# A change to a kernel

A Trainium2 kernel in raw Bass. Each change is traced through the code before it is run; then its result is given, and at the end why.

## The inputs

From the reference program:

~~~python
kernel_name = 'mk_seq_preln_d4_jaxref_r8_07a5ff'
~~~

The reference program's inputs, by name, type and shape:

~~~text
L0_attn_x: float32 [16, 256, 128]
L0_attn_Wqkv: float32 [384, 128]
L0_attn_Wproj: float32 [128, 128]
L0_attn_bproj: float32 [128]
L0_ffn_w_gate: int32 [384, 128]
L0_ffn_w_up: int32 [384, 128]
L0_ffn_w_down: int32 [128, 384]
L1_attn_Wqkv: float32 [128, 384]
L1_attn_bqkv: float32 [384]
L1_attn_Wout: float32 [128, 128]
L1_attn_bout: float32 [128]
L1_ffn_router_w: float32 [16, 128]
L1_ffn_correction_bias: float32 [16]
L1_ffn_gate_w: float32 [16, 128, 32]
L1_ffn_up_w: float32 [16, 128, 32]
L1_ffn_down_w: float32 [16, 32, 128]
L1_ffn_shared_gate_w: float32 [256, 128]
L1_ffn_shared_up_w: float32 [256, 128]
L1_ffn_shared_down_w: float32 [128, 256]
L2_attn_in_proj_w: float32 [128, 128]
L2_attn_conv_w: float32 [128, 1, 4]
L2_attn_conv_b: float32 [128]
L2_attn_W_q: float32 [128, 128]
L2_attn_W_k: float32 [128, 128]
L2_attn_W_v: float32 [128, 128]
L2_attn_W_alpha: float32 [128, 128]
L2_attn_b_alpha: float32 [128]
L2_attn_W_beta: float32 [128, 128]
L2_attn_b_beta: float32 [128]
L2_attn_out_proj_w: float32 [128, 128]
L2_ffn_W1: float32 [512, 128]
L2_ffn_b1: float32 [512]
L2_ffn_W2: float32 [128, 512]
L2_ffn_b2: float32 [128]
L3_attn_Wr: float32 [128, 2]
L3_attn_br: float32 [2]
L3_attn_step_bias: float32 [3]
L3_attn_ln1_g: float32 [128]
L3_attn_ln1_b: float32 [128]
L3_attn_ln2_g: float32 [128]
L3_attn_ln2_b: float32 [128]
L3_attn_ls1: float32 [128]
L3_attn_ls2: float32 [128]
L3_attn_Wqkv: float32 [128, 384]
L3_attn_Wout: float32 [128, 128]
L3_attn_Wgate: float32 [128, 128]
L3_attn_Win_ssm: float32 [128, 256]
L3_attn_conv_w: float32 [128, 1, 4]
L3_attn_conv_b: float32 [128]
L3_attn_Wout_ssm: float32 [128, 128]
L3_attn_Wg: float32 [128, 8]
L3_attn_W1: float32 [8, 128, 256]
L3_attn_W2: float32 [8, 256, 128]
L3_attn_W3: float32 [8, 128, 256]
L3_ffn_router_kernel_DE: float32 [128, 8]
L3_ffn_kernel_gating_EDF: float32 [8, 128, 256]
L3_ffn_kernel_up_EDF: float32 [8, 128, 256]
L3_ffn_kernel_down_EFD: float32 [8, 256, 128]
~~~

## The kernel

This version passes the check below. Parts that the changes do not touch are left out, as marked.

~~~python
from contextlib import ExitStack
import numpy as np
import concourse.bass as bass
from concourse import mybir
F32 = mybir.dt.float32
F32R = mybir.dt.float32r
BF16 = mybir.dt.bfloat16
I32 = mybir.dt.int32
ALU = mybir.AluOpType
ACT = mybir.ActivationFunctionType
AX = mybir.AxisListType
P = 128
BATCH, T, C = 16, 256, 128
TILES = BATCH * T // P
BLK = 512
NBLK = BATCH * T // BLK
H, HD = 16, 8
# ... lines 18 to 20 left out
PACK = {
    "l0": [("wq", 128), ("wkv", 256), ("wproj", 128), ("bproj", 128)],
    "l1a": [("wq", 512), ("wk", 512), ("wv", 128), ("wout", 128), ("bq", 4), ("bk", 4), ("bv", 128), ("bout", 128)],
    "l1f": [("router", 16), ("bias", 16), ("gate", 768), ("up", 768), ("down", 768)],
    "l2a": [("win", 128), ("cw", 4), ("cb", 1), ("w5", 640), ("ba", 128), ("bb", 128), ("wout", 128)],
    "l2f": [("w1", 512), ("w2", 512), ("b1", 4), ("b2", 128)],
    "l3a": [("wr", 2), ("br", 2), ("sb", 3), ("g1", 1), ("be1", 1), ("g2", 1), ("be2", 1), ("ls1", 128), ("ls2", 128),
            ("wq", 512), ("wk", 512), ("wv", 128), ("wout", 128), ("wgate", 128), ("win", 256), ("cw", 4), ("cb", 1),
            ("wssm", 128), ("wg", 8)],
# ... lines 30 to 37 stand in the diff
class Signal:
    def __init__(self, sem, per, base):
        self.sem, self.per, self.base = sem, per, base
    def at(self, it, k=None):
        return self.base + it * self.per + (self.per if k is None else k)
def begun(it):
    return not isinstance(it, int) or it > 0
# ... lines 45 to 53 left out
class Kernel:
    def __init__(self, nc, ctx, dram):
# ... lines 56 to 58 left out
        self.phases = []
        self.ps = ctx.enter_context(nc.psum_tensor("ps", [P, 8, 512], F32))
        self.X = self.sb("X", [P, TILES, C])
        self.XT = self.sb("XT", [P, TILES * P])
        self.w, self.wload = {}, {}
# ... lines 64 to 70 stand in the diff
        at = 4096
        for name in ("l0", "l1a", "l1f"):
            self.alloc_pack(name, self.region[:, at:at + width[name]])
            at += width[name]
        self.wl0f = self.region[:, at:at + INTS]
        assert at + INTS <= self.region.shape[1]
# ... lines 77 to 84 stand in the diff
        self.vare = self.sb("vare", [P, 4])
        self.rstd = self.sb("rstd", [P, 4])
        self.xn = self.sb("xn", [P, 4, C])
        self.logits = self.sb("logits", [P, TILES, 16])
        self.combine = self.sb("combine", [P, TILES, 16])
        self.small = self.sb("small", [P, 512])
        self.arrive = {n: self.sem("arrive_" + n) for n in
                       ("x", "const", "mask", "l0", "wint", "l1a", "l1f", "l2a", "l2f", "l3a", "l3m", "l3f")}
# ... lines 93 to 95 left out
    def sb(self, name, shape, dt=F32):
        return self.ctx.enter_context(self.nc.sbuf_tensor(name, shape, dt))
# ... lines 98 to 100 left out
    def signals(self, blocks, **per):
        found = {}
        for name, n in per.items():
            if name not in self.events:
                self.events[name] = [self.sem(name), 1 if name in PRIMED else 0]
            sem, base = self.events[name]
            found[name] = Signal(sem, n, base)
            self.events[name][1] = base + n * blocks
        return found
    def alloc_pack(self, name, ap):
        at, views = 0, {}
# ... lines 112 to 116 left out
    def carve(self, *shapes, base=None):
        out, at = [], 0
        base = self.scr if base is None else base
        for s in shapes:
            n = int(np.prod(s))
            v = base[:, at:at + n]
            if len(s) == 2:
                v = v.rearrange("p (a b) -> p a b", b=s[1])
            elif len(s) == 3:
                v = v.rearrange("p (a b c) -> p a b c", b=s[1], c=s[2])
            elif len(s) == 4:
                v = v.rearrange("p (a b c d) -> p a b c d", b=s[1], c=s[2], d=s[3])
            out.append(v)
            at += n
        assert at <= base.shape[1], (at, base.shape)
        return out
# ... lines 133 to 146 left out
class Norm:
    def __init__(self, k, tiles, bank, router=None, tail_t=None, scale=None, shift=None, src=None):
        self.k, self.J, self.bank, self.router, self.tail_t = k, tiles, bank, router, tail_t
        self.scale, self.shift, self.src = scale, shift, src
# ... lines 151 to 177 left out
    def pool(self, pool, it):
# ... lines 179 to 184 left out
        if self.router is not None:
            pool.wait_ge(self.e["xt_ready"].sem, self.e["xt_ready"].at(it))
            k.step(pool)
            pool.tensor_copy(k.XT[:, bass.ts(it, self.J * P)], self.tail_t).then_inc(self.e["kept"].sem, 1)
# ... lines 189 to 196 left out
    def pe_route(self, pe, it):
        k = self.k
        pe.wait_ge(self.e["xt_ready"].sem, self.e["xt_ready"].at(it))
        if begun(it):
            pe.wait_ge(self.e["logits_read"].sem, self.e["logits_read"].at(it - 1))
# ... lines 202 to 206 left out
    def act(self, act, it):
# ... lines 208 to 210 left out
        if self.router is not None:
# ... lines 212 to 215 left out
            dst = self.tail_t
        else:
            dst = k.XT[:, bass.ts(it, self.J * P)]
        if self.scale is None:
            act.activation(dst, src, ACT.Copy).then_inc(self.e["xt_ready"].sem, 1)
        else:
            act.activation(dst, src, ACT.Identity, bias=self.shift, scale=self.scale).then_inc(self.e["xt_ready"].sem, 1)
    def act_route(self, act, it):
# ... lines 224 to 228 left out
        ins.then_inc(self.e["logits_read"].sem, 1)
def phase_setup(k):
    nc = k.nc
    ln = Norm(k, 4, 0)
    def sp(sp):
        for name in ("const", "l0"):
            sp.dma_start(k.wload[name], k.dram[name]).then_inc(k.arrive[name], 16)
        sp.dma_start(k.X[:, :, :], k.dram["x"]).then_inc(k.arrive["x"], 16)
        sp.dma_start(k.wint, k.dram["wint"]).then_inc(k.arrive["wint"], 16)
        sp.dma_start(k.mpack[:, :], k.dram["mask"]).then_inc(k.arrive["mask"], 16)
# ... lines 239 to 247 left out
        pool.tensor_copy(k.wl0f, k.wint)
        pool.drain()
        pool.tensor_scalar(k.wl0f, k.wl0f, 1.0 / 127.0, None, ALU.mult)
        pool.drain()
    def dve(dve):
# ... lines 253 to 259 stand in the diff
        pe.wait_ge(k.arrive["const"], 16)
        over(pe, NBLK, lambda it: ln.pe(pe, it))
    k.add_phase(sp=sp, pool=pool, dve=dve, act=act, pe=pe)
def phase_linear_attention(k):
    nc, ps, w, cst = k.nc, k.ps, k.w["l0"], k.w["const"]
    e = k.signals(NBLK, xs_ready=1, q_ready=1, kv_ready=1, neg_ready=2, exp_ready=2, phi_ready=1, v_ready=1,
                  prod_ready=1, bd_ready=1, out_ready=1, norm_ready=1, proj_ready=1, proj_read=1)
    ln = Norm(k, 4, 7)
    xs, qneg, kneg, phq, phk, vb, bd, ksb, rden, oT, tmp = k.carve(
# ... lines 269 to 273 left out
    def pool(pool):
        pool.memset(vb[:, :, 128:129], 1.0)
        def body(it):
# ... lines 277 to 279 left out
            pool.tensor_copy(xs, k.XT[:, bass.ts(it, BLK)]).then_inc(e["xs_ready"].sem, 1)
            ln.pool(pool, it)
        over(pool, NBLK, body)
    def pe(pe):
        pe.wait_ge(k.arrive["l0"], 16)
        def body(it, late):
            if begun(it):
                pe.wait_ge(e["phi_ready"].sem, e["phi_ready"].at(it - 1))
            pe.matmul(ps[:, 0, :], w["wq"], k.XT[:, bass.ts(it, BLK)], start=True, stop=True).then_inc(e["q_ready"].sem, 1)
            pe.wait_ge(e["xs_ready"].sem, e["xs_ready"].at(it))
# ... lines 290 to 315 left out
    def act(act):
        def body(it, late):
            for n, t in enumerate((qneg, kneg)):
                act.wait_ge(e["neg_ready"].sem, e["neg_ready"].at(it, n + 1))
                act.activation(t, t, ACT.Exp).then_inc(e["exp_ready"].sem, 1)
# ... lines 321 to 325 left out
            act.activation(vb[:, :, 0:128].rearrange("p (b t) c -> p b t c", b=2), kpart(128),
                           ACT.Copy).then_inc(e["v_ready"].sem, 1)
        over_late(act, NBLK, body, lambda it: ln.act(act, it))
    def dve(dve):
        dve.wait_ge(k.arrive["l0"], 16)
        def body(it):
# ... lines 332 to 356 left out
            dve.tensor_tensor(oT, ps[:, 4, :], rden, ALU.mult).then_inc(e["norm_ready"].sem, 1)
# ... lines 358 to 368 left out
def phase_ffn(k, w, chunks, per_y, func=ACT.Silu, b1=None, comb_t=None, routed=0, comb=None, finish=None, ln=None,
              pre=None, store=None):
    nc, ps = k.nc, k.ps
# ... lines 372 to 376 left out
    sil, hT, acc, hu, tmp = k.carve((2, 512), (2, 512), (4, 128), (512,), (4, 128))
    gate, up, down = w
    def pe(pe):
        if pre:
            pre(pe)
        def gu(it, c):
# ... lines 383 to 399 left out
            if c < routed:
                pe.matmul(ps[:, 6, :], k.w["const"]["sel16"][0:16, c * P:(c + 1) * P],
                          comb_t[0:16, bass.ts(it, BLK)], start=True, stop=True).then_inc(e["spread"].sem, 1)
# ... lines 403 to 425 left out
        def late(it):
            if ln:
                ln.pe(pe, it)
                if ln.router is not None:
                    ln.pe_route(pe, it)
        over_late(pe, NBLK, body, late)
    def act(act):
        def one(it, c):
# ... lines 434 to 441 left out
            else:
# ... lines 443 to 447 left out
                act.activation(hT[:, c % 2, :], ps[:, 2 * (c % 2), :], func, bias=b1[:, c:c + 1]).then_inc(e["h_ready"].sem, 1)
# ... lines 449 to 454 left out
        def late(it):
            if ln:
                ln.act(act, it)
                if ln.router is not None:
                    ln.act_route(act, it)
# ... lines 460 to 527 left out
def spread_last(ap, m):
    return ap.rearrange("p (n a) -> p n a", a=1).broadcast_to([P, ap.shape[1], m])
def phase_route_groups(k, comb_t):
    nc, ps, cst, w = k.nc, k.ps, k.w["const"], k.w["l1f"]
    e = k.signals(1, bounded=1, score_exp=1, combined=1)
    t = k.signals(NBLK, staged=1, comb_turned=1, comb_kept=1)
    expn, score, sb, eq, picked, sel, top, gs, g1, g2, geq, stage = k.carve(
        (32, 16), (32, 16), (32, 16), (32, 16), (32, 16), (32, 16), (256,), (32, 4), (32, 4), (32, 4), (32, 4), (4, 16))
    def act(act):
        act.wait_ge(e["bounded"].sem, e["bounded"].at(0))
        act.activation(expn, expn, ACT.Exp, scale=-1.0).then_inc(e["score_exp"].sem, 1)
        def body(it):
            act.wait_ge(t["comb_turned"].sem, t["comb_turned"].at(it))
            act.activation(comb_t[0:16, bass.ts(it, BLK)], ps[0:16, 0, :], ACT.Copy).then_inc(t["comb_kept"].sem, 1)
# ... lines 542 to 552 left out
    def pool(pool):
        pool.wait_ge(e["combined"].sem, e["combined"].at(0))
        def body(it):
# ... lines 556 to 558 left out
            pool.tensor_copy(stage, k.combine[:, bass.ts(it, 4), :]).then_inc(t["staged"].sem, 1)
# ... lines 560 to 568 left out
        dve.tensor_tensor(sb, score, row4(w["bias"], TILES), ALU.add)
# ... lines 570 to 603 left out
def phase_route_two(k, renormalise):
    cst = k.w["const"]
    e = k.signals(1, shifted=1, prob_exp=1)
    v, p, eq, picked, sel, top, pair = k.carve((32, 8), (32, 8), (32, 8), (32, 8), (32, 8), (128,), (2, 32))
# ... lines 608 to 610 left out
    def act(act):
        act.wait_ge(e["shifted"].sem, e["shifted"].at(0))
        act.activation(v, v, ACT.Exp).then_inc(e["prob_exp"].sem, 1)
        if soft:
            act.wait_ge(s["gap_ready"].sem, s["gap_ready"].at(0))
            act.activation(pair[:, 0, :], pair[:, 0, :], ACT.Exp).then_inc(s["gap_exp"].sem, 1)
    def dve(dve):
        dve.tensor_reduce(top[:, 0:TILES], k.logits[:, :, 0:8], AX.X, ALU.max)
        dve.drain()
        dve.tensor_tensor(v, k.logits[:, :, 0:8], spread_last(top[:, 0:TILES], 8),
                          ALU.subtract).then_inc(e["shifted"].sem, 1)
# ... lines 622 to 633 left out
        if soft:
            dve.tensor_reduce(pair[:, 1, :], v, AX.X, ALU.max)
            dve.drain()
            dve.tensor_tensor(pair[:, 0, :], pair[:, 1, :], pair[:, 0, :], ALU.subtract).then_inc(s["gap_ready"].sem, 1)
# ... lines 638 to 650 left out
        else:
            dve.tensor_tensor(sel, sel, picked, ALU.add)
            dve.drain()
            dve.tensor_tensor(sel, sel, p, ALU.mult)
            dve.drain()
            dve.tensor_reduce(top[:, 0:TILES], sel, AX.X, ALU.add)
# ... lines 657 to 659 left out
            dve.reciprocal(top[:, TILES:2 * TILES], top[:, 0:TILES])
            dve.drain()
            dve.tensor_tensor(k.combine[:, :, 0:8], sel, spread_last(top[:, TILES:2 * TILES], 8), ALU.mult)
    k.add_phase(act=act, dve=dve)
def over_staged(eng, n, body, late, stages):
    body(0, lambda stage: None)
    with eng.Fori(1, n) as it:
        body(it, lambda stage: late(it - 1, stage))
    for stage in range(stages):
# ... lines 669 to 692 stand in the diff
            pool.drain()
            pool.tensor_scalar(bm[:, 0:4], w["bq"], cst["isl"][:, 0:1], None, ALU.mult)
            pool.tensor_scalar(bm[:, 4:8], w["bk"], cst["isl"][:, 1:2], None, ALU.mult)
        else:
            pool.memset(bm, 0.0)
        pool.drain().then_inc(k.ready[name], 1)
        def body(it, late):
            if begun(it):
                pool.wait_ge(e["proj_in"].sem, e["proj_in"].at(it - 1))
            k.step(pool)
            pool.tensor_copy(xs, k.XT[:, bass.ts(it, 256)]).then_inc(e["xs_ready"].sem, 1)
            late(0)
        over_staged(pool, BATCH, body, lambda it, stage: ln.pool(pool, it), 1)
    def pe(pe):
# ... lines 707 to 794 stand in the diff
                for t in range(2):
                    ins = pe.transpose(ps[:, 7, t * P:(t + 1) * P], O[:, t, :], cst["ident"])
                ins.then_inc(e["heads_turned"].sem, 1)
            if stage == 2:
                pe.wait_ge(e["oT_kept"].sem, e["oT_kept"].at(it))
                for t in range(2):
                    ins = pe.matmul(ps[:, 7, 256 + t * P:256 + (t + 1) * P], oT[:, t * P:(t + 1) * P], w["wout"],
                                    start=True, stop=True)
                ins.then_inc(e["proj_ready"].sem, 1)
            if stage == 3:
                pe.wait_ge(e["proj_read"].sem, e["proj_read"].at(it))
                ln.pe(pe, it)
            if stage == 4:
                ln.pe_route(pe, it)
# ... lines 809 to 830 stand in the diff
                act.wait_ge(e["heads_turned"].sem, e["heads_turned"].at(it))
                act.activation(oT, ps[:, 7, 0:256], ACT.Copy).then_inc(e["oT_kept"].sem, 1)
            if stage == 1:
                ln.act(act, it)
            if stage == 2:
                ln.act_route(act, it)
        over_staged(act, BATCH, body, late, 3)
    def dve(dve):
# ... lines 839 to 899 stand in the diff
    for n in range(1, 4):
        dve.drain()
        dve.scalar_tensor_tensor(c[:, :, n:T], x[:, :, 0:T - n], cw[:, 3 - n:4 - n], c[:, :, n:T], ALU.mult, ALU.add)
    dve.drain()
def two(ap):
    return ap.rearrange("p (s t) -> p s t", s=2)
def phase_delta_inputs(k, qkv, alpha, beta):
    nc, ps, w = k.nc, k.ps, k.w["l2a"]
    e = k.signals(NBLK, xp_ready=1, conv_ready=1, conv_gate=1, xc_ready=1, five_ready=1, gates_ready=1,
                  gates_kept=1, squares=1, norms_ready=1, inverse_norms=1, five_read=1)
    c, sg, xc, gz, sq, n2, rn, ab = k.carve(
# ... lines 911 to 934 left out
        def late(it):
            act.wait_ge(e["five_ready"].sem, e["five_ready"].at(it))
            act.activation(sq, ps[:, 1:5, 0:256], ACT.Square).then_inc(e["squares"].sem, 1)
            act.wait_ge(e["gates_ready"].sem, e["gates_ready"].at(it))
            act.activation(gz, gz, ACT.Sigmoid).then_inc(e["gates_kept"].sem, 1)
# ... lines 940 to 956 left out
        def late(it):
            dve.wait_ge(e["five_ready"].sem, e["five_ready"].at(it))
            dve.tensor_tensor(gz[:, 1], tiles4(ps[:, 5, :]), row4(w["bb"]), ALU.add)
            dve.wait_ge(e["squares"].sem, e["squares"].at(it))
            dve.tensor_tensor(gz[:, 0], ps[:, 1:5, 384:512], row4(w["ba"]), ALU.add).then_inc(e["gates_ready"].sem, 1)
            dve.tensor_reduce(n2.rearrange("p a b -> p (a b)"), sq.rearrange("p a (b d) -> p (a b) d", d=64), AX.X, ALU.add)
            dve.drain()
            dve.tensor_scalar(n2, n2, 1e-24, None, ALU.max).then_inc(e["norms_ready"].sem, 1)
            dve.wait_ge(e["gates_kept"].sem, e["gates_kept"].at(it))
            dve.tensor_reduce(ab, gz.rearrange("p a j (h d) -> p (a j h) d", d=64), AX.X, ALU.add)
            dve.drain()
            dve.tensor_scalar(alpha[:, bass.ts(it, 4), :], ab[:, 0:8].rearrange("p (j h) -> p j h", h=2), 1.0 / 64, None,
                              ALU.mult)
            dve.tensor_scalar(beta[:, bass.ts(it, 4), :], ab[:, 8:16].rearrange("p (j h) -> p j h", h=2), 1.0 / 64, None,
                              ALU.mult)
            dve.tensor_scalar(ab[:, 8:16], ab[:, 8:16], 1.0 / 64, None, ALU.mult)
            dve.drain()
            dve.wait_ge(e["inverse_norms"].sem, e["inverse_norms"].at(it))
            for j in range(4):
                t = it * 4 + j
                dve.tensor_tensor(qkv[:, t, 0:256].rearrange("p (b d) -> p b d", d=64),
                                  ps[:, 1 + j, 0:256].rearrange("p (b d) -> p b d", d=64), spread_last(rn[:, j, :], 64),
                                  ALU.mult)
                ins = dve.tensor_tensor(qkv[:, t, 256:384].rearrange("p (b d) -> p b d", d=64),
                                        ps[:, 1 + j, 256:384].rearrange("p (b d) -> p b d", d=64),
                                        spread_last(ab[:, 8 + 2 * j:10 + 2 * j], 64), ALU.mult)
            ins.then_inc(e["five_read"].sem, 1)
            dve.drain()
        over_late(dve, NBLK, body, late)
    k.add_phase(pe=pe, act=act, pool=pool, dve=dve)
def phase_decays(k, alpha, la, gam):
    ps, cst = k.ps, k.w["const"]
# ... lines 989 to 996 left out
    def pe(pe):
# ... lines 998 to 1000 left out
        pe.matmul(ps[:, 0, 64:128], cst["gt"], flat, start=True, stop=True).then_inc(e["log_sums"].sem, 1)
    k.add_phase(dve=dve, act=act, pe=pe)
def phase_delta_rule(k, qkv, beta, la, gam):
    nc, ps, cst, w = k.nc, k.ps, k.w["const"], k.w["l2a"]
# ... lines 1005 to 1009 left out
    ln = Norm(k, 4, 7)
# ... lines 1011 to 1013 left out
    at = [0]
# ... lines 1015 to 1025 left out
    U, S, R, QS, O, oT, tmp = more(4, 128), more(2, 128), more(2, 128), more(2, 128), more(4, 128), more(512,), more(4, 128)
    bv, wk = nat[:, :, 3, :], None
# ... lines 1028 to 1033 left out
    def pool(pool):
        def body(it):
# ... lines 1036 to 1040 left out
            heads = lambda ap: ap.rearrange("p t (h d) -> p t h d", d=64)
# ... lines 1042 to 1056 left out
            pool.tensor_tensor(ratio, ratio, row4(cst["upinc"], 8), ALU.mult).then_inc(e["ratio_ready"].sem, 1)
# ... lines 1058 to 1138 left out
    def act(act):
        def body(it, late):
            act.wait_ge(e["qk_turned"].sem, e["qk_turned"].at(it))
            act.activation(kqT.rearrange("p t n c -> p t (n c)"), ps[:, 0:4, 0:384], ACT.Copy).then_inc(e["qk_kept"].sem, 1)
# ... lines 1143 to 1145 left out
            act.activation(ratio.rearrange("p (t h) c -> p h t c", h=2),
                           ps[:, 4:6, :].rearrange("p h (t c) -> p h t c", c=P), ACT.Exp).then_inc(e["ratio_exp"].sem, 1)
            late()
            act.wait_ge(e["u0_ready"].sem, e["u0_ready"].at(it))
            act.activation(U.rearrange("p (b c) d -> p c b d", c=2)[:, 0], tiles4(ps[:, 0, 0:256]),
                           ACT.Copy).then_inc(e["u0_kept"].sem, 1)
            act.wait_ge(e["u1_ready"].sem, e["u1_ready"].at(it))
            act.activation(U.rearrange("p (b c) d -> p c b d", c=2)[:, 1], tiles4(ps[:, 3, 0:256]),
                           ACT.Copy).then_inc(e["u1_kept"].sem, 1)
            act.wait_ge(e["o_turned"].sem, e["o_turned"].at(it))
            act.activation(oT, ps[:, 5, :], ACT.Copy).then_inc(e["oT_kept"].sem, 1)
        over_late(act, NBLK, body, lambda it: ln.act(act, it))
    def dve(dve):
        def body(it):
# ... lines 1160 to 1181 left out
                        dve.tensor_tensor(Xm[:, us, :], row4(cst["ident"]), T1[:, us, :], ALU.subtract)
                        ins = dve.tensor_tensor(XTm[:, us, :], row4(cst["ident"]), tiles4(ps[:, 3 * hf + 2, :]), ALU.subtract)
# ... lines 1184 to 1190 left out
            dve.tensor_tensor(S, tiles4(ps[:, 1, 0:256]), row4(cst["bd64"], 2), ALU.mult).then_inc(e["s_kept"].sem, 1)
# ... lines 1192 to 1199 left out
            dve.tensor_tensor(R, bv.rearrange("p (b c) d -> p c b d", c=2)[:, 1], R, ALU.subtract).then_inc(e["rhs_ready"].sem, 1)
# ... lines 1201 to 1213 left out
def phase_ternary(k, names):
    ps, cst, w = k.ps, k.w["const"], k.w["l2f"]
# ... lines 1216 to 1245 left out
def phase_mix_inputs(k, xp, ssm, gate, wsum, rest):
    nc, ps, w, cst = k.nc, k.ps, k.w["l3a"], k.w["const"]
    e = k.signals(NBLK, xs_ready=1, xz_ready=1, nat_in=1, z_gate=1, g_gate=1, r_biased=1, r_kept=1,
                  conv_ready=1, conv_gate=1, ssm_in=1, ssm_out=1, ssm_read=1, gg_used=1)
    xs, c, sg, zg, u, gg, r, al, hl, tm = k.carve(
        (512,), (512,), (512,), (512,), (512,), (4, 128), (4, 4), (4, 1), (3, 4), (4, 4))
    def pool(pool):
        def body(it):
# ... lines 1254 to 1256 left out
            pool.tensor_copy(xs, k.XT[:, bass.ts(it, BLK)]).then_inc(e["xs_ready"].sem, 1)
        over(pool, NBLK, body)
    def pe(pe):
        def body(it, late):
# ... lines 1261 to 1266 left out
            pe.wait_ge(e["xs_ready"].sem, e["xs_ready"].at(it))
# ... lines 1268 to 1272 left out
        def late(it):
            pe.wait_ge(e["ssm_in"].sem, e["ssm_in"].at(it))
            for j in range(4):
                ins = pe.matmul(ps[:, 4, j * P:(j + 1) * P], u[:, j * P:(j + 1) * P], w["wssm"], start=True, stop=True)
            ins.then_inc(e["ssm_out"].sem, 1)
# ... lines 1278 to 1300 left out
            dve.tensor_tensor(r[:, :, 1:4], tm[:, :, 1:2].broadcast_to([P, 4, 3]), row4(w["sb"]), ALU.add)
# ... lines 1302 to 1327 left out
        def late(it):
            dve.wait_ge(e["ssm_out"].sem, e["ssm_out"].at(it))
            for j in range(4):
                ins = dve.tensor_scalar(ssm[:, it * 4 + j, :], ps[:, 4, j * P:(j + 1) * P],
                                        rest[:, bass.ds(it * 4 + j, 1)], None, ALU.mult)
            ins.then_inc(e["ssm_read"].sem, 1)
        over_late(dve, NBLK, body, late)
    k.add_phase(pe=pe, act=act, pool=pool, dve=dve)
def eight_layers(nc, dram):
    with ExitStack() as ctx:
        k = Kernel(nc, ctx, dram)
        region = lambda at, n: k.region[:, at:at + n * TILES].rearrange("p (t c) -> p t c", t=TILES)
        X = k.X
        phase_setup(k)
        phase_linear_attention(k)
        def add_y(bias=None):
# ... lines 1344 to 1356 left out
        def add_attention(dve, it, y, tmp, e):
            dve.tensor_tensor(tmp, y, row4(k.w["l1a"]["bout"], 2), ALU.add).then_inc(e["proj_read"].sem, 1)
# ... lines 1359 to 1362 left out
        tail_t = k.sb("tail_t", [P, 256])
# ... lines 1364 to 1370 left out
        heads = lambda at: k.small[:, at:at + 64].rearrange("p (t h) -> p t h", h=2)
# ... lines 1372 to 1381 left out
        phase_ffn(k, (w["w1"], None, w["w2"]), 4, 4, func=ACT.Gelu, b1=w["b1"], finish=add_y(w["b2"]), ln=None,
                  store=lambda e: load_experts)
# ... lines 1384 to 1386 left out
        def blend(dve, it, y, tmp, e):
            tl = bass.ts(it, 2)
            dve.tensor_tensor(tmp, y, gate[:, tl, :], ALU.mult).then_inc(e["proj_read"].sem, 1)
# ... lines 1390 to 1400 left out
        def halted(dve, it, acc, tmp, e):
            dve.tensor_tensor(acc, acc, row4(w["ls2"]), ALU.mult)
            dve.drain()
            dve.tensor_tensor(acc, acc, xp[:, bass.ts(it, 4), :], ALU.add)
            dve.drain()
            for j in range(4):
                dve.scalar_tensor_tensor(X[:, it * 4 + j, :], acc[:, j, :], k.small[:, bass.ds(320 + it * 4 + j, 1)],
                                         X[:, it * 4 + j, :], ALU.mult, ALU.add)
            dve.drain()
        m = k.w["l3m"]
        f = k.w["l3f"]
        def experts_here(pe):
            pe.wait_ge(k.arrive["l3m"], 16)
# ... lines 1414 to 1423 stand in the diff
            dve.tensor_tensor(xb, xb, acc, ALU.add)
            dve.drain()
        def store(e):
            def sp(sp):
                def body(it):
                    sp.wait_ge(e["rows_done"].sem, e["rows_done"].at(it))
                    sp.dma_start(dram["out"][:, bass.ts(it, 4), :], X[:, bass.ts(it, 4), :]).then_inc(k.stored, 16)
# ... lines 1431 to 1433 left out
        phase_ffn(k, (f["gate"], f["up"], f["down"]), 16, 2, comb=k.combine, finish=last, ln=None, store=store)
# ... lines 1435 to 1453 left out
    ln = Norm(k, 4, 7, scale=w["g1"], shift=w["be1"], src=lambda t: xp[:, t, :])
# ... lines 1455 to 1493 left out
def heads_four(w):
    m = w.reshape(w.shape[0], 4, 4, 1, HD)
    return np.broadcast_to(m, (w.shape[0], 4, 4, 4, HD)).reshape(w.shape[0], 512)
def heads_four_bias(b):
    return np.broadcast_to(b.reshape(4, 4, 1, HD), (4, 4, 4, HD)).reshape(4, P).T
def constants():
    f = np.float32
    i, j = np.arange(P)[:, None], np.arange(P)[None, :]
    c = {"ident": i == j, "low": i >= j, "upinc": i <= j, "gt": i > j}
    c["lvl"] = np.concatenate([(i // (2 * n) == j // (2 * n)) & (i % (2 * n) >= n) & (j % (2 * n) < n)
                               for n in (1, 2, 4, 8, 16, 32, 64)], 1)
    c["bd8"] = i // 8 == j // 8
    c["bd64"] = i // 64 == j // 64
    c["isl"] = np.stack([(np.arange(P) % 32) // 8 >= 2, ((np.arange(P) % 32) // 8) % 2 == 1], 1)
    c["code16"] = rows(16 - np.arange(16))
# ... lines 1509 to 1521 stand in the diff
    g = lambda n: a[n]
    w = {}
    qkv = g("L0_attn_Wqkv").T
    w["l0"] = dict(wq=qkv[:, 0:128], wkv=qkv[:, 128:384], wproj=g("L0_attn_Wproj").T, bproj=rows(g("L0_attn_bproj")))
    qkv, b = g("L1_attn_Wqkv"), g("L1_attn_bqkv")
    w["l1a"] = dict(wq=heads_four(qkv[:, 0:128]), wk=heads_four(qkv[:, 128:256]), wv=qkv[:, 256:384],
                    wout=g("L1_attn_Wout"), bq=heads_four_bias(b[0:128]), bk=heads_four_bias(b[128:256]),
                    bv=rows(b[256:384]), bout=rows(g("L1_attn_bout")))
    flat = lambda m: m.transpose(1, 0, 2).reshape(P, -1)
    w["l1f"] = dict(router=g("L1_ffn_router_w").T, bias=rows(g("L1_ffn_correction_bias")),
                    gate=np.concatenate([flat(g("L1_ffn_gate_w")), g("L1_ffn_shared_gate_w").T], 1),
                    up=np.concatenate([flat(g("L1_ffn_up_w")), g("L1_ffn_shared_up_w").T], 1),
                    down=np.concatenate([chunked(g("L1_ffn_down_w").reshape(512, P)),
# ... lines 1535 to 1543 left out
    w["l3a"] = dict(wr=g(n + "Wr"), br=rows(g(n + "br")), sb=rows(g(n + "step_bias")),
# ... lines 1545 to 1547 left out
                    wq=heads_four(qkv[:, 0:128]), wk=heads_four(qkv[:, 128:256]), wv=qkv[:, 256:384],
# ... lines 1549 to 1574 left out
~~~

## The check

Each version is built for the chip and then run in the instruction-level simulator with its race detector on. The run must end, and the outputs must be finite and agree with the reference within bounds. A version can fail by a data race, a semaphore race, a deadlock, NaN or inf, wrong values, a read of memory that it has not written, or a refusal by the build. The simulator fills memory that was never written with NaN and refuses most reads of bytes that still belong to an earlier tile.

## Change 1, to the kernel above

~~~diff
--- before.py
+++ after.py
@@ -30,8 +30,8 @@
     "l3m": [("gate", 2048), ("up", 2048), ("down", 2048)],
     "l3f": [("router", 8), ("gate", 2048), ("up", 2048), ("down", 2048)],
     "const": [("ident", 128), ("low", 128), ("upinc", 128), ("gt", 128), ("lvl", 7 * 128), ("bd8", 128), ("bd64", 128),
-              ("isl", 2), ("code16", 16), ("code4", 4), ("sel16", 512), ("selm", 512)],
-    "maskc": [("i100", 128), ("mnat", 512), ("mtr", 512)],
+              ("isl", 2), ("code16", 16), ("code4", 4), ("sel16", 512)],
+    "maskc": [("i100", 128), ("mnat", 512)],
 }
 INTS = 3 * 384
 PRIMED = ("kept", "logits_ready", "logits_read", "five_read")
@@ -64,7 +64,7 @@
         self.region = self.sb("region", [P, TILES * 384])
         self.scr = self.sb("scr", [P, 5888])
         self.scr2 = self.sb("scr2", [P, 9728])
-        self.scr_r = self.sb("scr_r", [P, 4368], F32R)
+        self.scr_r = self.sb("scr_r", [P, 7680], F32R)
         width = {n: sum(c for _, c in PACK[n]) for n in PACK}
         for name in ("const", "l2a", "l2f", "l3a"):
             self.alloc_pack(name, self.sb("w_" + name, [P, width[name]])[:, :])
@@ -77,8 +77,7 @@
         self.wint = self.region[:, 0:INTS].bitcast(I32)
         self.alloc_pack("l3m", self.scr2[:, 0:width["l3m"]])
         self.alloc_pack("l3f", self.region[:, 4096:4096 + width["l3f"]])
-        self.mpack = self.sb("w_mask", [P, 1152], BF16)
-        self.selr = self.sb("selr", [P, 512], F32R)
+        self.mpack = self.sb("w_mask", [P, 640], BF16)
         self.neghalf = self.sb("neghalf", [P, 64])
         self.stats = self.sb("stats", [P, 4, 6])
         self.mv = self.sb("mv", [P, 4, 2])
@@ -253,7 +252,6 @@
         dve.wait_ge(k.arrive["x"], 16)
         over(dve, NBLK, lambda it: ln.dve(dve, it))
         dve.wait_ge(k.arrive["const"], 16)
-        dve.tensor_copy(k.selr[:, :], k.w["const"]["selm"])
     def act(act):
         over(act, NBLK, lambda it: ln.act(act, it))
     def pe(pe):
@@ -669,24 +667,22 @@
         late(n - 1, stage)
 def phase_attention(k, name, w, biased, causal, finish, ln):
     nc, ps, cst = k.nc, k.ps, k.w["const"]
-    e = k.signals(BATCH, xs_ready=1, proj_in=2, half_ready=8, qk_split=1, values_in=1, nat_ready=8, max_ready=8,
-                  max_turned=8, max_kept=8, tr_ready=8, prob_ready=8, av_done=8, heads_ready=1, heads_turned=1,
+    e = k.signals(BATCH, xs_ready=1, proj_in=5, half_ready=9, split_ready=5, nat_ready=8, max_ready=8, prob_ready=8,
+                  prob_turned=8, high_ready=8, low_ready=8, av_done=8, rden_ready=1, heads_ready=1, heads_turned=1,
                   oT_kept=1, proj_ready=1, proj_read=1)
-    VW = HD + 1
-    xs, V, Pt, O, rden, oT, nf, bm, tmp, zero = k.carve(
-        (256,), (2, H * VW), (2, 2, 512), (2, 128), (2, H), (256,), (2, 2), (8,), (2, 128), (8,))
-    qa, ka, th, mT, nm = k.carve((4, 256), (4, 256), (8, 256), (128,), (2, 2, 2), base=k.scr_r)
-    i100 = k.mpack[:, 0:128]
-    mnat, mtr = k.mpack[:, 128:640], k.mpack[:, 640:1152]
+    xs, O, both, rden, sums, oT, nf, bm, tmp, zero = k.carve(
+        (256,), (2, 128), (2 * H, HD), (2 * H,), (2, H), (256,), (2, 2, 2), (8,), (2, 128), (8,),
+        base=k.scr)
+    Pn, = k.carve((2, 2, 512), base=k.scr2[:, 6144:8192])
+    qa, ka, th, V, Pt = k.carve((4, 256), (4, 256), (4, 256), (2, H, 2 * HD), (2, 2, 1024), base=k.scr_r)
+    Pt = Pt.rearrange("p b s (a c) -> p b s a c", a=2)
+    i100, mnat = k.mpack[:, 0:128], k.mpack[:, 128:640]
+    values_ps = ps[:, 5, 0:256]
     def proj(n):
         return ps[:, n // 2, (n % 2) * 256:(n % 2) * 256 + 256]
-    def head(u, a):
-        return u // 2, 2 * (u % 2) + a
     def pool(pool):
         pool.wait_ge(k.arrive[name], 16)
         pool.memset(zero, 0.0)
-        pool.memset(mT.bitcast(F32), 0.0)
-        pool.memset(V.rearrange("p t (h d) -> p (t h) d", d=VW)[:, :, HD:VW], 1.0)
         pool.tensor_scalar(w["wq"], w["wq"], float(HD) ** -0.5, None, ALU.mult)
         if biased:
             pool.tensor_scalar(w["bq"], w["bq"], float(HD) ** -0.5, None, ALU.mult)
@@ -707,88 +703,82 @@
         pe.wait_ge(k.ready[name], 1)
         pe.wait_ge(k.arrive["mask"], 16)
         pe.wait_ge(k.arrive["l1f"], 16)
-        def scores_nat(it, u):
-            if u:
-                pe.wait_ge(e["max_ready"].sem, e["max_ready"].at(it, u))
-            g = u // 2
+        def scores(it, u):
+            g, b = u // 2, 2 * (u % 2)
             for qt in range(2):
                 for a in range(2):
-                    r = slice(32 * head(u, a)[1], 32 * head(u, a)[1] + 32)
-                    ins = pe.matmul(ps[:, a, qt * 256:(qt + 1) * 256], qa[r, g, qt * P:(qt + 1) * P], ka[r, g, :],
+                    r = slice(64 * (u % 2) + 32 * a, 64 * (u % 2) + 32 * a + 32)
+                    ins = pe.matmul(ps[:, b + a, qt * 256:(qt + 1) * 256], qa[r, g, qt * P:(qt + 1) * P], ka[r, g, :],
                                     start=True, stop=not causal)
                 if causal:
                     for a in range(2):
-                        ins = pe.matmul(ps[:, a, qt * 256:(qt + 1) * 256], i100, mnat[:, qt * 256:(qt + 1) * 256],
+                        ins = pe.matmul(ps[:, b + a, qt * 256:(qt + 1) * 256], i100, mnat[:, qt * 256:(qt + 1) * 256],
                                         start=False, stop=True)
             ins.then_inc(e["nat_ready"].sem, 1)
-        def scores_tr(it, u):
-            if u >= 2:
-                pe.wait_ge(e["prob_ready"].sem, e["prob_ready"].at(it, u - 1))
-            g, b = u // 2, 2 + 2 * (u % 2)
-            for kt in range(2):
-                for a in range(2):
-                    r = slice(32 * head(u, a)[1], 32 * head(u, a)[1] + 32)
-                    pe.matmul(ps[:, b + a, kt * 256:(kt + 1) * 256], ka[r, g, kt * P:(kt + 1) * P], qa[r, g, :],
-                              start=True, stop=False)
-                for a in range(2):
+        def turn(u):
+            for a in range(2):
+                for kt in range(2):
                     for qt in range(2):
-                        sel = k.selr[:, (2 * qt + a) * P:(2 * qt + a + 1) * P]
-                        last = qt == 1 and not causal
-                        ins = pe.matmul(ps[:, b + a, kt * 256 + qt * P:kt * 256 + (qt + 1) * P], sel, mT,
-                                        start=False, stop=last)
-                    if causal:
-                        ins = pe.matmul(ps[:, b + a, kt * 256:(kt + 1) * 256], i100, mtr[:, kt * 256:(kt + 1) * 256],
-                                        start=False, stop=True)
-            ins.then_inc(e["tr_ready"].sem, 1)
+                        at = kt * 256 + qt * P
+                        ins = pe.transpose(ps[:, 4 + a, at:at + P], Pn[:, u % 2, a, qt * 256 + kt * P:qt * 256 + (kt + 1) * P],
+                                           cst["ident"])
+            ins.then_inc(e["prob_turned"].sem, 1)
         def values(it, u):
-            pe.wait_ge(e["prob_ready"].sem, e["prob_ready"].at(it, u + 1))
+            pe.wait_ge(e["low_ready"].sem, e["low_ready"].at(it, u + 1))
             for a in range(2):
-                g, j = head(u, a)
-                h = 4 * g + j
+                h = 2 * u + a
                 for qt in range(2):
-                    for kt in range(2):
-                        at = kt * 256 + qt * P
-                        ins = pe.matmul(ps[:, 6, (qt * H + h) * VW:(qt * H + h + 1) * VW], Pt[:, u % 2, a, at:at + P],
-                                        V[:, kt, h * VW:(h + 1) * VW], start=(kt == 0), stop=(kt == 1))
+                    for s in range(2):
+                        for kt in range(2):
+                            at = kt * 256 + qt * P
+                            ins = pe.matmul(ps[:, 6, (qt * H + h) * 16:(qt * H + h + 1) * 16],
+                                            Pt[:, u % 2, s, a, at:at + P], V[:, kt, h, :],
+                                            start=(s == 0 and kt == 0), stop=(s == 1 and kt == 1))
             ins.then_inc(e["av_done"].sem, 1)
         def body(it, late):
-            if begun(it):
-                pe.wait_ge(e["max_ready"].sem, e["max_ready"].at(it - 1))
+            x = k.XT[:, bass.ts(it, 256)]
+            if begun(it):
                 pe.wait_ge(e["prob_ready"].sem, e["prob_ready"].at(it - 1, 7))
-            x = k.XT[:, bass.ts(it, 256)]
             for n in range(8):
-                wn = (w["wq"] if n < 4 else w["wk"])[:, (n % 4) * P:(n % 4 + 1) * P]
+                if n == 4 and begun(it):
+                    pe.wait_ge(e["prob_ready"].sem, e["prob_ready"].at(it - 1))
+                wn = (w["wq"] if n % 2 == 0 else w["wk"])[:, (n // 2) * P:(n // 2 + 1) * P]
                 ins = pe.matmul(proj(n), wn, x, start=True, stop=True)
-                if n == 3:
+                if n % 2:
                     ins.then_inc(e["proj_in"].sem, 1)
             late(0)
             pe.wait_ge(e["xs_ready"].sem, e["xs_ready"].at(it))
             for t in range(2):
-                ins = pe.matmul(ps[:, 4, t * P:(t + 1) * P], xs[:, t * P:(t + 1) * P], w["wv"], start=True, stop=True)
+                ins = pe.matmul(values_ps[:, t * P:(t + 1) * P], xs[:, t * P:(t + 1) * P], w["wv"], start=True,
+                                stop=not biased)
+                if biased:
+                    ins = pe.matmul(values_ps[:, t * P:(t + 1) * P], cst["upinc"][0:1, :], w["bv"][0:1, :], start=False,
+                                    stop=True)
             ins.then_inc(e["proj_in"].sem, 1)
-            pe.wait_ge(e["qk_split"].sem, e["qk_split"].at(it))
-            scores_nat(it, 0)
+            pe.wait_ge(e["split_ready"].sem, e["split_ready"].at(it, 2))
+            scores(it, 0)
+            pe.wait_ge(e["split_ready"].sem, e["split_ready"].at(it, 4))
+            scores(it, 1)
             late(1)
-            pe.wait_ge(e["values_in"].sem, e["values_in"].at(it))
             for u in range(8):
-                pe.wait_ge(e["max_ready"].sem, e["max_ready"].at(it, u + 1))
-                pe.transpose(ps[0:8, 6, 384:512], nm.rearrange("p q s a -> p (q s a)").bitcast(F32),
-                             cst["ident"]).then_inc(e["max_turned"].sem, 1)
-                if u < 7:
-                    scores_nat(it, u + 1)
-                pe.wait_ge(e["max_kept"].sem, e["max_kept"].at(it, u + 1))
+                pe.wait_ge(e["prob_ready"].sem, e["prob_ready"].at(it, u + 1))
+                if u < 6:
+                    scores(it, u + 2)
+                if u == 0:
+                    pe.wait_ge(e["split_ready"].sem, e["split_ready"].at(it))
+                else:
+                    pe.wait_ge(e["low_ready"].sem, e["low_ready"].at(it, u))
+                turn(u)
                 if u:
                     values(it, u - 1)
-                scores_tr(it, u)
                 if u == 1:
                     late(2)
                 if u == 4:
                     late(3)
-                if u == 5:
+                if u == 6:
                     late(4)
         def late(it, stage):
             if stage == 0:
-                pe.wait_ge(e["prob_ready"].sem, e["prob_ready"].at(it))
                 values(it, 7)
             if stage == 1:
                 pe.wait_ge(e["heads_ready"].sem, e["heads_ready"].at(it))
@@ -809,22 +799,46 @@
         over_staged(pe, BATCH, body, late, 5)
     def act(act):
         act.wait_ge(k.ready[name], 1)
+        def exponentials(it, u):
+            act.wait_ge(e["max_ready"].sem, e["max_ready"].at(it, u + 1))
+            if u >= 2:
+                act.wait_ge(e["prob_turned"].sem, e["prob_turned"].at(it, u - 1))
+            for a in range(2):
+                for qt in range(2):
+                    h = 2 * u + a
+                    ins = act.activation(Pn[:, u % 2, a, qt * 256:(qt + 1) * 256],
+                                         ps[:, 2 * (u % 2) + a, qt * 256:(qt + 1) * 256], ACT.Exp,
+                                         bias=nf[:, u % 2, qt, a:a + 1], accum_out=sums[:, qt, h:h + 1])
+            ins.then_inc(e["prob_ready"].sem, 1)
         def body(it, late):
             for n in range(8):
-                if n % 4 == 0:
-                    act.wait_ge(e["proj_in"].sem, e["proj_in"].at(it, 1 + n // 4))
-                act.activation(th[:, n, :], proj(n), ACT.Identity, bias=bm[:, n:n + 1],
-                               scale=cst["isl"][:, n // 4:n // 4 + 1]).then_inc(e["half_ready"].sem, 1)
-            late(0)
+                if n % 2 == 0:
+                    act.wait_ge(e["proj_in"].sem, e["proj_in"].at(it, n // 2 + 1))
+                    if n >= 4:
+                        act.wait_ge(e["split_ready"].sem, e["split_ready"].at(it, n // 2 - 1))
+                side = 4 * (n % 2) + n // 2
+                act.activation(th[:, n % 4, :], proj(n), ACT.Identity, bias=bm[:, side:side + 1],
+                               scale=cst["isl"][:, n % 2:n % 2 + 1]).then_inc(e["half_ready"].sem, 1)
+            act.wait_ge(e["proj_in"].sem, e["proj_in"].at(it))
+            if begun(it):
+                act.wait_ge(e["av_done"].sem, e["av_done"].at(it - 1))
+            act.activation(V[:, :, :, 0:HD], values_ps.rearrange("p (t h d) -> p t h d", t=2, d=HD),
+                           ACT.Copy).then_inc(e["half_ready"].sem, 1)
+            if begun(it):
+                act.wait_ge(e["rden_ready"].sem, e["rden_ready"].at(it - 1))
+            exponentials(it, 0)
             for u in range(8):
-                act.wait_ge(e["tr_ready"].sem, e["tr_ready"].at(it, u + 1))
+                if u < 7:
+                    exponentials(it, u + 1)
+                if u == 0:
+                    late(0)
+                act.wait_ge(e["prob_turned"].sem, e["prob_turned"].at(it, u + 1))
                 if u >= 2:
                     act.wait_ge(e["av_done"].sem, e["av_done"].at(it, u - 1))
-                b = 2 + 2 * (u % 2)
-                act.activation(Pt[:, u % 2, :, :], ps[:, b:b + 2, :], ACT.Exp).then_inc(e["prob_ready"].sem, 1)
+                act.activation(Pt[:, u % 2, 0, :, :], ps[:, 4:6, :], ACT.Copy).then_inc(e["high_ready"].sem, 1)
                 if u == 5:
                     late(1)
-                if u == 6:
+                if u == 7:
                     late(2)
         def late(it, stage):
             if stage == 0:
@@ -839,61 +853,52 @@
         dve.wait_ge(k.ready[name], 1)
         def maxima(it, u):
             dve.wait_ge(e["nat_ready"].sem, e["nat_ready"].at(it, u + 1))
-            if u:
-                dve.wait_ge(e["max_turned"].sem, e["max_turned"].at(it, u))
-            dve.tensor_reduce(nf.rearrange("p q a -> p a q"),
-                              ps[:, 0:2, :].rearrange("p a (q s) -> p a q s", q=2), AX.X, ALU.max, negate=True)
-            dve.drain()
-            dve.tensor_copy(nm[:, :, 0, :], nf)
-            dve.drain()
-            dve.tensor_tensor(nm[:, :, 1, :], nf, nm[:, :, 0, :].bitcast(F32),
-                              ALU.subtract).then_inc(e["max_ready"].sem, 1)
+            b = 2 * (u % 2)
+            dve.tensor_reduce(nf[:, u % 2].rearrange("p q a -> p a q"),
+                              ps[:, b:b + 2, :].rearrange("p a (q s) -> p a q s", q=2), AX.X, ALU.max,
+                              negate=True).then_inc(e["max_ready"].sem, 1)
         def body(it, late):
+            late(0)
             for n in range(8):
                 dve.wait_ge(e["half_ready"].sem, e["half_ready"].at(it, (n | 1) + 1))
-                dst = (qa if n < 4 else ka)[:, n % 4, :]
-                b = zero[:, 0:1] if not biased else (w["bq"] if n < 4 else w["bk"])[:, n % 4:n % 4 + 1]
-                ins = dve.scalar_tensor_tensor(dst, proj(n), b, th[:, n, :].bitcast(F32), ALU.add, ALU.subtract)
-            ins.then_inc(e["qk_split"].sem, 1)
-            dve.wait_ge(e["proj_in"].sem, e["proj_in"].at(it))
-            vdst = V.rearrange("p t (h d) -> p t h d", d=VW)[:, :, :, 0:HD]
-            vsrc = ps[:, 4, 0:256].rearrange("p (t h d) -> p t h d", t=2, d=HD)
-            for t in range(2):
-                if biased:
-                    ins = dve.tensor_tensor(vdst[:, t], vsrc[:, t], w["bv"].rearrange("p (h d) -> p h d", d=HD), ALU.add)
-                else:
-                    ins = dve.tensor_copy(vdst[:, t], vsrc[:, t])
-            ins.then_inc(e["values_in"].sem, 1)
-            late(0)
+                dst = (ka if n % 2 else qa)[:, n // 2, :]
+                b = zero[:, 0:1] if not biased else (w["bk"] if n % 2 else w["bq"])[:, n // 2:n // 2 + 1]
+                ins = dve.scalar_tensor_tensor(dst, proj(n), b, th[:, n % 4, :].bitcast(F32), ALU.add, ALU.subtract)
+                if n % 2:
+                    ins.then_inc(e["split_ready"].sem, 1)
+            dve.wait_ge(e["half_ready"].sem, e["half_ready"].at(it))
+            dve.tensor_tensor(V[:, :, :, HD:2 * HD], values_ps.rearrange("p (t h d) -> p t h d", t=2, d=HD),
+                              V[:, :, :, 0:HD].bitcast(F32), ALU.subtract).then_inc(e["split_ready"].sem, 1)
             maxima(it, 0)
+            late(1)
+            maxima(it, 1)
             for u in range(8):
-                dve.wait_ge(e["max_turned"].sem, e["max_turned"].at(it, u + 1))
-                if u:
-                    dve.wait_ge(e["tr_ready"].sem, e["tr_ready"].at(it, u))
-                dve.tensor_copy(mT[0:8, :], ps[0:8, 6, 384:512]).then_inc(e["max_kept"].sem, 1)
-                if u < 7:
-                    maxima(it, u + 1)
+                if u < 6:
+                    maxima(it, u + 2)
+                dve.wait_ge(e["high_ready"].sem, e["high_ready"].at(it, u + 1))
+                dve.tensor_tensor(Pt[:, u % 2, 1, :, :], ps[:, 4:6, :], Pt[:, u % 2, 0, :, :].bitcast(F32),
+                                  ALU.subtract).then_inc(e["low_ready"].sem, 1)
                 if u == 2:
-                    late(1)
-                if u == 3:
                     late(2)
+                if u == 4:
+                    late(3)
         def late(it, stage):
             if stage == 0:
+                dve.wait_ge(e["prob_ready"].sem, e["prob_ready"].at(it))
+                dve.reciprocal(rden, sums.rearrange("p t h -> p (t h)")).then_inc(e["rden_ready"].sem, 1)
+            if stage == 1:
                 dve.wait_ge(e["av_done"].sem, e["av_done"].at(it))
-                heads = ps[:, 6, 0:2 * H * VW].rearrange("p (t h d) -> p t h d", t=2, d=VW)
-                dve.reciprocal(rden, heads[:, :, :, HD])
+                dve.tensor_reduce(both, ps[:, 6, :].rearrange("p (h s d) -> p h d s", s=2, d=HD), AX.X, ALU.add)
                 dve.drain()
-                for t in range(2):
-                    ins = dve.tensor_tensor(O[:, t, :].rearrange("p (h d) -> p h d", d=HD), heads[:, t, :, 0:HD],
-                                            spread_last(rden[:, t, :], HD), ALU.mult)
-                ins.then_inc(e["heads_ready"].sem, 1)
-            if stage == 1:
+                dve.tensor_tensor(O.rearrange("p t (h d) -> p (t h) d", d=HD), both, spread_last(rden, HD),
+                                  ALU.mult).then_inc(e["heads_ready"].sem, 1)
+            if stage == 2:
                 dve.wait_ge(e["proj_ready"].sem, e["proj_ready"].at(it))
                 finish(dve, it, ps[:, 7, 256:512].rearrange("p (t c) -> p t c", c=P), tmp, e)
                 ln.stats(dve, it)
-            if stage == 2:
+            if stage == 3:
                 ln.normalise(dve, it)
-        over_staged(dve, BATCH, body, late, 3)
+        over_staged(dve, BATCH, body, late, 4)
     k.add_phase(pool=pool, pe=pe, act=act, dve=dve)
 def conv_taps(dve, c, x, cw, cb):
     dve.tensor_scalar(c, x, cw[:, 3:4], cb, ALU.mult, ALU.add)
@@ -1414,10 +1419,10 @@
             pe.wait_ge(k.arrive["l3f"], 16)
         def late_load(sp):
             sp.dma_start(k.wload["l3f"], dram["l3f"]).then_inc(k.arrive["l3f"], 16)
-        tail4 = k.sb("tail4", [P, 512])
+        tail4 = k.scr2[:, 8192:8704]
         phase_ffn(k, (m["gate"], m["up"], m["down"]), 16, 2, comb=k.combine, finish=halted,
                   pre=experts_here,
-                  ln=Norm(k, 4, 7, router=f["router"], tail_t=tail4[:, :]), store=lambda e: late_load)
+                  ln=Norm(k, 4, 7, router=f["router"], tail_t=tail4), store=lambda e: late_load)
         phase_route_two(k, "softmax")
         def last(dve, it, acc, tmp, e):
             xb = X[:, bass.ts(it, 4), :]
@@ -1509,13 +1514,10 @@
     c["code4"] = rows(4 - np.arange(4))
     e = np.arange(P)[:, None]
     c["sel16"] = (e < 16) & (e == np.arange(512)[None, :] // 32)
-    s = np.arange(512)[None, :] // P
-    c["selm"] = (e < 8) & (e // 4 == s // 2) & (e % 2 == s % 2)
     out = np.concatenate([np.asarray(c[n], f) for n, _ in PACK["const"]], 1)
     q, s = np.arange(P)[:, None], np.arange(T)[None, :]
     m = [np.where(i == j, 100.0, 0.0)]
     m += [np.where(s > q + P * t, -100.0, 0.0) for t in range(2)]
-    m += [np.where(q + P * t > s, -100.0, 0.0) for t in range(2)]
     return out, np.concatenate(m, 1).astype(np.float32)
 def layout(x):
     a = {n: np.asarray(v) for n, v in x.items()}
~~~

### Trace

**Step 1. Hunks in order.**
- PACK: `selm` (512) leaves `const`, and `mtr` leaves `maskc`.
- Buffers: `scr_r` goes from 4368 to 7680 F32R; `mpack` from 1152 to 640 BF16; `selr` is removed, with its copy in setup.
- Attention signals: `proj_in` 2→5, `half_ready` 8→9. New are `split_ready`, `prob_turned`, `high_ready`, `low_ready` and `rden_ready`; the max-transpose signals go.
- Carves: `Pn` in `scr2[6144:8192]`; V becomes (2,16,16); Pt becomes (2,2,2,512); `sums` and `both` are new.
- PE: scores in banks 0-3, `turn` in 4-5, values in 6, V projection in 5, bias by a K=1 matmul.
- ACT: exponentials with `accum_out`, and the high copy.
- DVE: the low remainders, the reciprocal of `sums`, four late stages.
- `tail4` moves to `scr2[8192:8704]`; the host-side `selm` and second mask go.

**Step 2. Does SBUF still fit?** Bytes per partition from the printed allocations: X 16384, XT 16384, region 49152, scr 23552, scr2 38912, scr_r 30720, giving 175104. `const` is now 2198 columns, 8792; l2a 1157, 4628; l2f 1156, 4624; l3a 2072, 8288. Running total: 201436. Adding mpack 1280, neghalf 256, stats/mv/vare/rstd 160, four buffers of 2048 and tail_t 1024 gives 212348. The Trainium skill's SBUF page leaves about 208 KiB after the descriptor scratch. That is a few hundred bytes free. It fits on the printed lines; an unseen `sb` call could tip it.

**Step 3. Carves.** `scr_r`: 1024+1024+1024+512+4096 = 7680, exact. `scr`: 256+256+256+32+32+256+8+8+256+8 = 1368, under 5888. `Pn` is 2048 in a 2048 slice. l3m occupies scr2 0:6144, so a load of it cannot touch `Pn` or `tail4`, and those two are disjoint. Whether some unseen AP sits at scr2 6144+ during attention is not printed.

**Step 4. Projection counts.** PE increments `proj_in` at n=1,3,5,7, then after the V projection: 5. ACT increments `half_ready` eight times plus the V copy: 9. DVE increments `split_ready` at n=1,3,5,7 plus V: 5. All match. Bias: n=3 gives `side` 4+1=5, the second k column of `bm`, with `isl` column 1; DVE uses `w["bk"]` column 1. These agree.

**Step 5. Can `th[n % 4]` be overwritten early?** ACT at n=4 waits `split_ready.at(it, 1)`, so DVE is through n=0,1. At n=6 it waits 2, covering n=2,3. DVE at n=4 waits half_ready 6, which ACT reaches. No overwrite and no circle.

**Step 6. Banks 0-3.** proj(n) sits in bank n//2. `scores(it,0)` writes banks 0,1 after split 2 (n≤3 consumed); `scores(it,1)` writes 2,3 after split 4. `scores(u+2)` follows `prob_ready.at(it, u+1)`, meaning exp(u) has read the pair, itself after maxima(u). At the next trip n=0 waits prob_ready 7 (u=6, banks 0,1), and n=4 waits all eight (u=7, banks 2,3). ACT and DVE never hold one bank together: exp(u) needs max_ready u+1, while the next maxima uses the other pair. The two row tiles in each pass write separate banks b and b+1.

**Step 7. Banks 4 and 5.** values_ps(it) is written after `late(0)`, where `values(it-1,7)` waited `low_ready` 8, so both readers of the last turned tile are done. ACT reads it, then DVE after half_ready 9. `turn(0)` waits all of `split_ready`; `turn(u)` waits `low_ready.at(it,u)`, covering the DVE read of tile u-1, and ACT's read came before that. Closed for u=0, 1, 7.

**Step 8. Is the bias matmul legal and right?** `cst["upinc"][0:1,:]` is i<=j at i=0, all ones, [1,128]; `w["bv"][0:1,:]` is [1,128]. Both are fp32 starting on partition 0. The start=True matmul precedes it on the same columns. t=1's start clears the bank's bits only after t=0's group has ended, so nothing is lost.

**Step 9. Bank 6.** The highest column is (16+15)*16+16 = 512, one bank. Each group's four matmuls run consecutively with one start, so clearing bits does no harm. Before `values(it,0)`, `late(1)` waits `heads_ready(it-1)`, after the DVE reduction read the bank. The result holds (P_hi+P_lo) times [V_hi, V_lo]; the reduction over `s` of `"p (h s d) -> p h d s"` gives 32×8, the shape of `both`. `sums` flattened as (qt,h) has the same order.

**Step 10. Buffer reuse.** Pn[u%2]: exp(u) waits `prob_turned.at(it,u-1)`, so turn(u-2) is over; across trips ACT already waited prob_turned 8. Pt[u%2]: the high copy waits `av_done.at(it,u-1)`, values(u-2) over; across trips ACT waits all of `av_done(it-1)` before writing V, which covers V too. `nf[u%2]`: maxima(u+2) needs nat_ready u+3, which needed prob_ready u+1. `sums`: ACT waits `rden_ready(it-1)` before exp(it,0). `rden` to the product and `both` to the product have a `drain` between. O is rewritten only after `late(2)` waited `proj_ready(it-1)`.

**Step 11. Deadlock, trip it≥1.** PE late(0) needs low_ready from the previous DVE body, already issued. DVE late(0) needs the previous prob_ready: fine. DVE maxima(0), late(1), maxima(1): heads_ready needs av_done, given in PE late(0). PE late(1) comes after scores 0 and 1. ACT exp(0), exp(1), then late(0) needs heads_turned from PE late(1). PE u=0: prob_ready 1, scores(2), turn(0). ACT high(0), DVE maxima(2), low(0). PE u=1 needs low 1, then late(2) needs oT_kept, given before ACT's high(0). DVE late(2) at u=2 needs proj_ready: given.

**Step 12. Later stages and the end.** PE late(3) at u=4 needs the DVE normalise at u=4, after low(4); this needs turn(4), which stands before late(3) on PE. ACT late(1) follows high(5), whose turn(5) comes after PE's late(3). PE late(4) at u=6 needs xt_ready from ACT u=5; ACT has already issued exp(6), so prob_ready 7 was available. ACT late(2) at u=7 follows. At u=7 no scores are issued. The tail calls run 5, 3 and 4 stages, matching the code. The bank of the route logits is in left-out lines; if it is 7, the next heads transpose follows ACT's next half_ready, hence the logits read.

**Step 13. Operands.** Each DVE subtraction has one PSUM input and one SBUF input. The fp32 Pn is transposed against the fp32 identity. V and Pt are written as F32R in every byte PE reads, so the removed memsets leave no hole. `tail4` is already an AP [P,512], matching J*P=512. No printed line still names `selr`, `selm` or `mtr`.

**Step 14. Weighing.** No fault appears on the printed lines. The riskiest new access is the reuse of banks 4 and 5 by `turn`, closed by the `low_ready` and `split_ready` waits. What remains is the SBUF margin of a few hundred bytes and possible unseen users of scr2 6144:8704. The forecast is a pass.

Verdict before the run: it passes the check (chance of passing: 80 in 100).

### Result

The version failed with a data race.

~~~text
PsumBankConflict: PSUM bank conflict (core 0): PE WRITE(ps) and the earlier Activation READ(ps) both use PSUM bank 7, partitions 0-31, and nothing orders them: the earlier instruction is Activation instruction #916 and engine PE is only synchronized with Activation instructions through #914.
Prior Instruction I-3675 : ACT Activation out=[dt.float32@logits_set:R[Activation_tmp_3673][[512, 128], [1, 16]]] in=[dt.float32@ps_set+3600:[[4096, 128], [1, 16]], 0, 1, 0] func=ActivationFunctionType.Copy  update:S[logits_read]++1
Current Instruction I-985 :  PE Matmult wait:S[heads_ready]>=16 out=[dt.float32@ps_set+3584:[[4096, 128], [1, 128]]] in=[dt.float32@w_const_set:[[2198, 128], [1, 128]], dt.float32@scr_set+256:[[5888, 128], [1, 128]]] start_tensor_calc=True stop_tensor_calc=True is_transpose=True tile_size=(128, 128) tile_position=(0, 0) 
~~~

## Trying a fix

PE writes bank 7 in a transpose that waits `heads_ready` >= 16, while ACT's 16-column read, which updates `logits_read`, is unordered before it. With 16 blocks and base 0 that wait is `late(15, 1)`, the first tail. In the loop the next body's `half_ready` and `split_ready` order the two; the tail has no body. Its `low_ready` and `av_done` chain reaches ACT only through the high copy of u=7, and the change puts `late(2)`, hence `act_route` for block 14, after that copy. Step 12 relied on a next `half_ready`. PE therefore needs block 14's `logits_read` before transposing. A wait at the reuse of the bank supplies it in loop and tail alike; moving ACT's stage would leave the order implicit. Both attention phases share this code.

~~~diff
--- before.py
+++ after.py
@@ -782,4 +782,6 @@
                 values(it, 7)
             if stage == 1:
+                if begun(it):
+                    pe.wait_ge(ln.e["logits_read"].sem, ln.e["logits_read"].at(it - 1))
                 pe.wait_ge(e["heads_ready"].sem, e["heads_ready"].at(it))
                 for t in range(2):
~~~

The wait uses the same count as `pe_route`, including its primed base when the loop reaches block 0. Block 14's logits read needs only `pe_route(14)`, which PE issued at u=6 of the last trip, so the wait closes no circle. Block 15's increment follows PE's later `pe_route(15)`, so it cannot race this wait. No buffer grows. The remaining risk is another tail race or a numerical fault hidden behind this first report; a pass is likely. Chance of passing: 82 in 100.

The patched version passed the check.

The pass confirms that a wait for block 14's `logits_read` is enough; it was not run on a chip. This cures the fault: the loop already had the order, so the wait adds an order only in the tail. "needs only `pe_route(14)`" is false: that read also follows ACT's u=7 high copy, hence `prob_turned` 8, which PE issues in the same body. Moving ACT's `late(2)` back to u=6 looks workable too, untested.

## Why change 1 failed

The deciding rule is in the message and in the Trainium skill's PSUM page: two engines on one bank and quadrant need an order between them, and an actual overlap raises `PSUM_COLLISION`. Disjoint columns do not excuse it. Before the change, ACT ran `late(2)` at u=6, ahead of its last `prob_ready`, and PE's `late(0)` waited for that signal before `values(it, 7)`. A chip is exposed too, but the DVE work between makes an actual overlap unlikely.

The trace in hindsight. Step 12 went wrong: "the next heads transpose follows ACT's next half_ready, hence the logits read". That holds only where a next body exists. The same step had just counted the tail calls, but it did not walk their waits, and step 11 had traced only "trip it≥1".

`over_staged` prints the tail: after `Fori`, `late(n - 1, stage)` runs alone. The diff shows the loss: on ACT, `if u == 6:` becomes `if u == 7:` behind the final `high_ready` increment. The PE wait on `prob_ready.at(it)` in stage 0 also goes, but keeping it would not have helped: the last `prob_ready` now comes before the last high copy on ACT, and `values(it, 7)` waits for `low_ready`, which follows that copy.

Step 14 repeated the error: "No fault appears on the printed lines" is false for this tail, and it named banks 4 and 5 as the riskiest access. The routing bank is in left-out lines, but scores, `turn` and values fill banks 0 to 6, which pointed to bank 7, as step 12 itself guessed.

To carry over. When a change moves a late stage past an engine's last signal in a software-pipelined loop, walk the tail calls separately. For each PSUM bank they rewrite, name the wait that covers the previous iteration's last reader without relying on a following body.
